# A change to a kernel

A Trainium2 kernel in Tile for eight cores. Each change is traced through the code before it is run; then its result is given, and at the end why.

## The inputs

From the reference program:

~~~python
kernel_name = 'mk_xattn_seq_d1_seqx_r4_64a91f'
~~~

The reference program's inputs, by name, type and shape, before any split over the cores:

~~~text
x: bfloat16 [16, 112, 320]
ctx_2048: bfloat16 [16, 375, 512]
fside_S_0: bfloat16 [112]
L0_xattn_W_q: bfloat16 [320, 320]
L0_xattn_W_k: bfloat16 [512, 320]
L0_xattn_W_v: bfloat16 [512, 320]
L0_xattn_W_k_ip: bfloat16 [512, 320]
L0_xattn_W_v_ip: bfloat16 [512, 320]
L0_xattn_W_out: bfloat16 [320, 320]
L0_xattn_b_out: bfloat16 [320]
~~~

## The kernel

This version passes the check below.

~~~python
from contextlib import ExitStack
from concourse import mybir
from concourse.libnrt import (
    PhysicalAddress,
    get_dma_mask_from_physical,
    logical_to_physical_core_id,
)
F32 = mybir.dt.float32
BF = mybir.dt.bfloat16
ACT = mybir.ActivationFunctionType
ALU = mybir.AluOpType
AX = mybir.AxisListType
ET = mybir.EngineType
S, C, E, H, DH, T, NIP = 112, 320, 512, 20, 16, 371, 4
TB = 124
NT = (124, 124, 123)
VW_ = 21
CH = 4
CW = CH * S
CS = (128, 128, 64)
LSC = 2.0 ** 20
GROUPS = [list(range(8))]
def input_shard_spec():
    b8 = ("core_a", "core_b", "hbm")
    return {"x": (b8, None, None), "ctx_2048": (b8, None, None)}
def kernel(tc, ins, outs):
    nc = tc.nc
    x, ctx, fside = ins["x"], ins["ctx_2048"], ins["fside_S_0"]
    W = {k: ins["L0_xattn_" + k] for k in ("W_q", "W_k", "W_v", "W_k_ip", "W_v_ip", "W_out", "b_out")}
    out = outs[0]
    PE, V, A, G, SP = nc.tensor, nc.vector, nc.scalar, nc.gpsimd, nc.sync
    with ExitStack() as st:
        sb = st.enter_context(tc.sbuf_pool(name="sb", bufs=1))
        ps_s = st.enter_context(tc.psum_pool(name="ps_s", bufs=2))
        ps_q = st.enter_context(tc.psum_pool(name="ps_q", bufs=1))
        ps_y = st.enter_context(tc.psum_pool(name="ps_y", bufs=2))
        ps_m = st.enter_context(tc.psum_pool(name="ps_m", bufs=2))
        ps_r = st.enter_context(tc.psum_pool(name="ps_r", bufs=1))
        def t(shape, dt, name):
            return sb.tile(shape, dt, name=name)
        def bank(kind, shape, dt=F32):
            return {"s": ps_s, "y": ps_y, "m": ps_m, "r": ps_r, "q": ps_q}[kind].tile(shape, dt, name=kind)
        cx = [t([TB, 3, E], BF, f"cx{b}") for b in range(2)]
        ip_sb = t([8, E], BF, "ip_sb")
        wk = t([128, 4, C], BF, "wk")
        wv = t([128, 4, C + 8], BF, "wv")
        wki = t([128, 4, C], BF, "wki")
        wvi = t([128, 4, C], BF, "wvi")
        wq = t([80, 4, C], BF, "wq")
        wo = t([128, 3, C], BF, "wo")
        x_sb = t([S, 2, C], BF, "x_sb")
        bb = t([1, C], BF, "bb")
        fs_b = t([S, 1], BF, "fs_b")
        fs = t([S, 1], F32, "fs")
        wz = t([128, 512], BF, "wz")
        ident = t([128, 128], BF, "ident")
        m8 = t([128, 8], F32, "m8")
        sel = t([128, CH, CH], BF, "sel")
        onr = t([1, S], BF, "onr")
        NPT = 3
        PT = [t([TB, 3, CW + 16], BF, f"PT{i}") for i in range(NPT)]
        PR = [t([TB, 3, CW + 16], BF, f"PR{i}") for i in range(NPT)]
        kT = [t([128, 3, 3 * TB], BF, f"kT{b}") for b in range(2)]
        qb = [t([128, 3, 8, S], BF, f"qb{b}") for b in range(2)]
        va = [t([TB, 3, H, VW_], BF, f"va{b}") for b in range(2)]
        gat = [t([S, 7, C], BF, f"gat{b}") for b in range(2)]
        cT = [t([128, 4, 3 * TB], BF, f"cT{b}") for b in range(2)]
        U = [[t([TB, 3 * TB], BF, f"U{b}{i}") for i in range(3)] for b in range(2)]
        xT = t([80, 4, 2 * S], BF, "xT")
        qT = t([128, 3, 2 * S], BF, "qT")
        ipn = t([8, E], BF, "ipn")
        sq = t([8, E], F32, "sq")
        n2 = t([8, 1], F32, "n2")
        ipT = t([128, 4, 8], BF, "ipT")
        bdk = t([128, 3, 2, 8, 4], BF, "bdk")
        bdv = t([128, 3, 2, 8, 4], BF, "bdv")
        aip = t([S, 2, 80], F32, "aip")
        VWt = [t([80, C], BF, f"VW{b}") for b in range(2)]
        osb = [t([S, C], BF, f"osb{b}") for b in range(2)]
        oview = out.rearrange("(r b) s c -> b s r c", b=2)
        def w512(w):
            return w[:, :].rearrange("(k p) c -> p k c", p=128)
        R, Q = {}, {}
        held = {}
        def setup():
            cv = [ctx[b, 0:372, :].rearrange("(p j) e -> p j e", j=3) for b in range(2)]
            A.preload_act_table_set("natural_log_exp_and_others")
            SP.dma_start(out=cx[0][:, 0, :], in_=cv[0][:, 0, :])
            SP.dma_start(out=cx[0][:, 1:3, :], in_=cv[0][:, 1:3, :])
            SP.dma_start(out=x_sb[:, 0, :], in_=x[0, :, :])
            SP.dma_start(out=wq[:], in_=W["W_q"][:, :].rearrange("(k p) c -> p k c", p=80))
            for b in range(2):
                SP.dma_start(out=ip_sb[4 * b:4 * b + 4, :], in_=ctx[b, 371:375, :])
            SP.dma_start(out=wk[:], in_=w512(W["W_k"]))
            SP.dma_start(out=x_sb[:, 1, :], in_=x[1, :, :])
            SP.dma_start(out=wv[:, :, 0:C], in_=w512(W["W_v"]))
            SP.dma_start(out=cx[1][:], in_=cv[1])
            SP.dma_start(out=wki[:], in_=w512(W["W_k_ip"]))
            SP.dma_start(out=wvi[:], in_=w512(W["W_v_ip"]))
            SP.dma_start(out=wo[:, 0:2, :], in_=W["W_out"][0:256, :].rearrange("(k p) c -> p k c", p=128))
            SP.dma_start(out=wo[0:64, 2, :], in_=W["W_out"][256:320, :])
            V.memset(wz[:], 0.0)
            pz = bank("y", [128, 512])
            for _ in range(4):
                PE.matmul(pz[:], lhsT=wz[:, 0:128], rhs=wz[:], start=True, stop=True)
            G.memset(ident[:], 1.0)
            G.affine_select(out=ident[:], in_=ident[:], pattern=[[-1, 128]], compare_op=ALU.is_equal,
                            fill=0.0, base=0, channel_multiplier=1)
            G.memset(m8[:], DH ** -0.5)
            G.affine_select(out=m8[:], in_=m8[:], pattern=[[-16, 8]], compare_op=ALU.is_ge,
                            fill=0.0, base=0, channel_multiplier=1)
            G.affine_select(out=m8[:], in_=m8[:], pattern=[[16, 8]], compare_op=ALU.is_ge,
                            fill=0.0, base=15, channel_multiplier=-1)
            G.dma_start(out=fs_b[:], in_=fside[:].unsqueeze(1))
            G.dma_start(out=bb[:], in_=W["b_out"][:].unsqueeze(0))
            for i in range(NPT):
                G.memset(PT[i][:, :, CW:CW + 16], 0.0)
                G.memset(PR[i][:, :, CW:CW + 16], 0.0)
            for b in range(2):
                G.memset(va[b][:, :, :, 16:17], 1.0)
                G.memset(kT[b][64:128, 2, :], 0.0)
                G.memset(qb[b][64:128, 2, :, :].bitcast(F32), 0.0)
            G.memset(sel[:], 0.0)
            G.memset(sel[:].rearrange("p a b -> p (a b)")[:, 0:CH * CH:CH + 1], 1.0)
            G.memset(onr[:], 1.0)
            G.memset(gat[0][:].bitcast(F32), 0.0)
            G.memset(gat[1][:].bitcast(F32), 0.0)
            held["cc"] = st.enter_context(tc.collective(replica_groups=GROUPS, shared_outs=[g[:] for g in gat], sems=2))
            G.tensor_copy(out=fs[:], in_=fs_b[:])
        def ctr_half(b, pc, half, js=(0, 1, 2)):
            for j in js:
                for k in (2 * half, 2 * half + 1):
                    PE.transpose(pc[half][:, k % 2, j * TB:(j + 1) * TB], cx[b][:, j, 128 * k:128 * (k + 1)], ident[0:TB, 0:TB])
        def cev(b, pc, half, eng):
            (V.tensor_copy if eng is V else A.copy)(out=cT[b][:, 2 * half:2 * half + 2, :], in_=pc[half][:])
        def xtrans(b, kind="m"):
            bs = slice(b * S, (b + 1) * S)
            px = bank(kind, [80, 4, S], BF)
            for k in range(4):
                PE.transpose(px[:, k, :], x_sb[:, b, 80 * k:80 * k + 80], ident[0:S, 0:S])
            V.tensor_copy(out=xT[:, :, bs], in_=px[:])
        def qproj(b, kind="m"):
            bs = slice(b * S, (b + 1) * S)
            pq = bank(kind, [128, 3, S])
            for i in range(3):
                for k in range(4):
                    PE.matmul(pq[0:CS[i], i, :], lhsT=wq[:, k, 128 * i:128 * i + CS[i]], rhs=xT[:, k, bs],
                              start=k == 0, stop=k == 3)
            A.copy(out=qT[:, 0:2, bs], in_=pq[:, 0:2, :])
            A.copy(out=qT[0:64, 2, bs], in_=pq[0:64, 2, :])
        def qblk(b, i, eng, h0=0, h1=8):
            bs = slice(b * S, (b + 1) * S)
            n = CS[i]
            h1 = min(h1, n // 16)
            eng.tensor_tensor(out=qb[b][0:n, i, h0:h1, :], in0=qT[0:n, i, bs].unsqueeze(1).broadcast_to([n, h1 - h0, S]),
                              in1=m8[0:n, h0:h1].unsqueeze(2).broadcast_to([n, h1 - h0, S]), op=ALU.mult)
        def kproj(b, i, kind="m"):
            pk = bank(kind, [128, 3 * TB])
            for k in range(4):
                PE.matmul(pk[0:CS[i]], lhsT=wk[:, k, 128 * i:128 * i + CS[i]], rhs=cT[b][:, k, :], start=k == 0, stop=k == 3)
            A.copy(out=kT[b][0:CS[i], i, :], in_=pk[0:CS[i]])
        def gram(b, i, kind="m"):
            pg = held["pg", b, i] = bank(kind, [TB, 3 * TB])
            for k in range(4):
                PE.matmul(pg[:, i * TB:], lhsT=cT[b][:, k, i * TB:(i + 1) * TB], rhs=cT[b][:, k, i * TB:], start=k == 0, stop=k == 3)
        def gevac(b, i):
            pg = held["pg", b, i]
            V.tensor_copy(out=U[b][i][:, i * TB:(i + 1) * TB], in_=pg[:, i * TB:(i + 1) * TB])
            if i < 2:
                A.mul(out=U[b][i][:, (i + 1) * TB:], in_=pg[:, (i + 1) * TB:], mul=2.0)
        def gram_(b, i):
            gram(b, i)
            gevac(b, i)
        def vproj(b, j, kind="m"):
            pv = bank(kind, [TB, C + 8])
            for k in range(4):
                PE.matmul(pv[:], lhsT=cT[b][:, k, j * TB:(j + 1) * TB], rhs=wv[:, k, :], start=k == 0, stop=k == 3)
            A.copy(out=va[b][:, j, :, 0:16], in_=pv[:, 0:C].rearrange("p (h d) -> p h d", d=16))
            V.tensor_copy(out=va[b][:, j, :, 17:21], in_=pv[:, C + 4 * b:C + 4 * b + 4].unsqueeze(1).broadcast_to([TB, H, 4]))
        def ip_sq():
            A.activation(out=sq[:], in_=ip_sb[:], func=ACT.Square, accum_out=n2[:])
        def ip_ln():
            V.tensor_scalar(out=n2[:], in0=n2[:], scalar1=1e-24, scalar2=None, op0=ALU.max)
            A.activation(out=n2[:], in_=n2[:], func=ACT.Ln, scale=LSC)
            A.activation(out=n2[:], in_=n2[:], func=ACT.Exp, scale=-0.5)
        def ip_nrm():
            V.tensor_scalar(out=ipn[:], in0=ip_sb[:], scalar1=n2[:], scalar2=0.5 * LSC, op0=ALU.mult, op1=ALU.mult)
        def ip_trans(kind="m"):
            pt = bank(kind, [128, 8, 8], BF)
            for k in range(4):
                PE.transpose(pt[:, k, :], ip_sb[:, 128 * k:128 * (k + 1)], ident[0:8, 0:8])
                PE.transpose(pt[:, 4 + k, :], ipn[:, 128 * k:128 * (k + 1)], ident[0:8, 0:8])
            V.tensor_copy(out=wv[:, :, C:C + 8], in_=pt[:, 4:8, :])
            V.tensor_copy(out=ipT[:], in_=pt[:, 0:4, :])
        def ip_kv(wt, bd, kind="m"):
            pk = bank(kind, [128, 3, 2, 4])
            for i in range(3):
                for k in range(4):
                    PE.matmul(pk[0:CS[i], i], lhsT=wt[:, k, 128 * i:128 * i + CS[i]], rhs=ipT[:, k, :], start=k == 0, stop=k == 3)
            for i in range(3):
                n, nh = CS[i], CS[i] // 16
                V.tensor_tensor(out=bd[0:n, i, :, 0:nh, :], in0=pk[0:n, i].unsqueeze(2).broadcast_to([n, 2, nh, 4]),
                                in1=m8[0:n, 0:nh].unsqueeze(1).unsqueeze(3).broadcast_to([n, 2, nh, 4]), op=ALU.mult)
        def ip_score(b, kind="m"):
            pa = bank(kind, [S, 80])
            for i in range(3):
                n, nh = CS[i], CS[i] // 16
                PE.matmul(pa[:, 32 * i:32 * i + 4 * nh], lhsT=qT[0:n, i, b * S:(b + 1) * S], rhs=bdk[0:n, i, b, 0:nh, :], start=True, stop=True)
            V.tensor_copy(out=aip[:, b, :], in_=pa[:])
        def ip_vw(b, kind="m"):
            pw = bank(kind, [80, C])
            for i in range(3):
                n, nh = CS[i], CS[i] // 16
                PE.matmul(pw[32 * i:32 * i + 4 * nh, :], lhsT=bdv[0:n, i, b, 0:nh, :], rhs=wo[0:n, i, :], start=True, stop=True)
            A.mul(out=VWt[b][:], in_=pw[:], mul=DH ** 0.5)
        def score(b, c, nb, j):
            i, half = c // 2, c % 2
            s_ = bank("s", [128, 512])
            PE.matmul(s_[0:NT[j], 0:CW], lhsT=kT[b][:, i, j * TB:j * TB + NT[j]],
                      rhs=qb[b][:, i, 4 * half:4 * half + 4, :], start=True, stop=True)
            A.activation(out=PT[nb][0:NT[j], j, 0:CW], in_=s_[0:NT[j], 0:CW], func=ACT.Exp)
        def ymul(b, nb, j):
            P_, Q_ = PT[nb], PR[nb]
            y_ = bank("y", [128, 512])
            for i2 in range(j + 1):
                PE.matmul(y_[0:NT[j], 0:CW], lhsT=U[b][i2][0:NT[i2], j * TB:j * TB + NT[j]],
                          rhs=P_[0:NT[i2], i2, 0:CW], start=i2 == 0, stop=i2 == j)
            V.tensor_tensor(out=Q_[0:NT[j], j, 0:CW], in0=y_[0:NT[j], 0:CW], in1=P_[0:NT[j], j, 0:CW], op=ALU.mult)
        def pv_(b, c, nb):
            for hh in range(CH):
                h = CH * c + hh
                for j in range(3):
                    PE.matmul(R[b][:, h * VW_:(h + 1) * VW_], lhsT=PT[nb][0:NT[j], j, hh * S:hh * S + 128],
                              rhs=va[b][0:NT[j], j, h, :], start=j == 0, stop=j == 2)
        def presum(nb):
            Q_ = PR[nb]
            G.tensor_tensor(out=Q_[:, 0, 0:CW], in0=Q_[:, 0, 0:CW], in1=Q_[:, 1, 0:CW], op=ALU.add)
            G.tensor_tensor(out=Q_[0:NT[2], 0, 0:CW], in0=Q_[0:NT[2], 0, 0:CW], in1=Q_[0:NT[2], 2, 0:CW], op=ALU.add)
        def nsq(b, c, nb, js, first=True, last=True):
            for j in js:
                for hh in range(CH):
                    PE.matmul(Q["q"][:, b, CH * c:CH * c + CH], lhsT=PR[nb][0:NT[j], j, hh * S:hh * S + 128], rhs=sel[0:NT[j], hh, :],
                              start=first and j == js[0] and hh == 0, stop=last and j == js[-1] and hh == CH - 1)
        tl = [dict() for _ in range(2)]
        def rview(b):
            return R[b][0:S, 0:420].rearrange("p (h w) -> p h w", w=VW_)
        def tail_r0():
            d = tl[0]
            rs = d["rs"] = t([S, H, VW_], F32, "rs0")
            A.copy(out=rs[:], in_=rview(0))
        def tail_z(b):
            d = tl[b]
            ez = d["ez"] = t([S, H], F32, f"ez{b}")
            rz = d["rz"] = t([S, H], F32, f"rz{b}")
            if b == 0:
                zc = d["rs"][:, :, 16:21]
            else:
                zt = t([S, H, 5], F32, f"zc{b}")
                zc = zt[:]
                V.tensor_copy(out=zc, in_=rview(b)[:, :, 16:21])
            d["z"], d["g"] = zc[:, :, 0], zc[:, :, 1:5]
            V.scalar_tensor_tensor(out=ez[:], in0=d["z"], scalar=1e-24, in1=d["z"], op0=ALU.mult, op1=ALU.mult)
            if b == 0:
                V.reciprocal(out=rz[:], in_=d["z"])
        def tail_a(b):
            d = tl[b]
            rz = d["rz"]
            at = d["at"] = t([S, H, DH], BF, f"at{b}")
            if b == 1:
                V.reciprocal(out=rz[:], in_=d["z"])
            src = rview(b) if b else d["rs"]
            (V if b else G).tensor_tensor(out=at[:], in0=src[:, :, 0:16], in1=rz[:].unsqueeze(2).broadcast_to([S, H, DH]), op=ALU.mult)
        def tail_w(b):
            d = tl[b]
            w_ = d["w"] = t([S, H], F32, f"w{b}")
            V.tensor_tensor(out=w_[:], in0=Q["q"][0:S, b, :], in1=d["ez"][:], op=ALU.max)
        def tail_ln(b):
            w_ = tl[b]["w"]
            A.activation(out=w_[:], in_=w_[:], func=ACT.Ln, scale=LSC)
            A.activation(out=w_[:], in_=w_[:], func=ACT.Exp, scale=-0.5)
        def tail_at(b, kind="m"):
            d = tl[b]
            aT = d["aT"] = t([128, 3, S], BF, f"aT{b}")
            pa = bank(kind, [128, 3, S], BF)
            for i in range(3):
                PE.transpose(pa[0:CS[i], i, :], d["at"][:, 8 * i:8 * i + CS[i] // 16, :], ident[0:S, 0:S])
            A.copy(out=aT[:, 0:2, :], in_=pa[:, 0:2, :])
            A.copy(out=aT[0:64, 2, :], in_=pa[0:64, 2, :])
        def tail_c1(b):
            d = tl[b]
            fu = d["fu"] = t([S, H, 4], F32, f"fu{b}")
            V.tensor_tensor(out=fu[:], in0=d["g"], in1=d["w"][:].unsqueeze(2).broadcast_to([S, H, 4]), op=ALU.mult)
        def tail_c2(b):
            fu = tl[b]["fu"]
            V.tensor_tensor(out=fu[:], in0=fu[:], in1=aip[:, b, :].rearrange("p (h n) -> p h n", n=4), op=ALU.add)
        def tail_c3(b):
            d = tl[b]
            mx = d["mx"] = t([S, H], F32, f"mx{b}")
            V.tensor_reduce(out=mx[:], in_=d["fu"][:], axis=AX.X, op=ALU.max)
        def tail_c4(b):
            d = tl[b]
            fu = d["fu"]
            V.tensor_tensor(out=fu[:], in0=fu[:], in1=d["mx"][:].unsqueeze(2).broadcast_to([S, H, 4]), op=ALU.subtract)
        def tail_ex(b):
            fu = tl[b]["fu"]
            A.activation(out=fu[:], in_=fu[:], func=ACT.Exp)
        def tail_d1(b):
            d = tl[b]
            sm = d["sm"] = t([S, H], F32, f"sm{b}")
            V.tensor_reduce(out=sm[:], in_=d["fu"][:], axis=AX.X, op=ALU.add)
        def tail_d2(b):
            sm = tl[b]["sm"]
            V.reciprocal(out=sm[:], in_=sm[:])
        def tail_d3(b):
            d = tl[b]
            pb = d["pb"] = t([S, H, 4], BF, f"pb{b}")
            V.scalar_tensor_tensor(out=pb[:], in0=d["fu"][:], scalar=fs[:], in1=d["sm"][:].unsqueeze(2).broadcast_to([S, H, 4]),
                                   op0=ALU.mult, op1=ALU.mult)
        def tail_pt(b, kind="m"):
            d = tl[b]
            pp = bank(kind, [80, S], BF)
            PE.transpose(pp[:], d["pb"][:], ident[0:S, 0:S])
            pbT = d["pbT"] = t([80, S], BF, f"pbT{b}")
            V.tensor_copy(out=pbT[:], in_=pp[:])
        def tail_o(b, kind="m"):
            d = tl[b]
            po = d["po"] = bank(kind, [S, C])
            PE.matmul(po[:], lhsT=ident[0:S, 0:S], rhs=x_sb[:, b, :], start=True, stop=False)
            PE.matmul(po[:], lhsT=onr[:], rhs=bb[:], start=False, stop=False)
            for i in range(3):
                PE.matmul(po[:], lhsT=d["aT"][0:CS[i], i, :], rhs=wo[0:CS[i], i, :], start=False, stop=False)
        def tail_e(b):
            d = tl[b]
            po = d["po"]
            PE.matmul(po[:], lhsT=d["pbT"][:], rhs=VWt[b][:], start=False, stop=True)
            if b == 0:
                A.copy(out=osb[b][:], in_=po[:])
            else:
                V.tensor_copy(out=osb[b][:], in_=po[:])
        def send(b):
            cc = held["cc"]
            recv = cc.sems[b]
            for arm in tc.SwitchCoreId([ET.Pool]):
                base = arm.logical - arm.logical % 8
                rank = arm.logical % 8
                phys = [logical_to_physical_core_id(base + r, arm.node_id_4, trn_type="TRN2") for r in range(8)]
                assert phys[rank] == arm.pa.phys
                if rank == 0:
                    cc.wait_entry_barrier(synchronizes=[gat[b][:]])
                    n = sum(bin(get_dma_mask_from_physical(phys[r], phys[0])).count("1") for r in range(1, 8))
                    cc.wait_inc(recv, n, acquire=[gat[b][:]])
                else:
                    pa = PhysicalAddress.from_phys(phys[0], node_id=arm.node_id_4)
                    cc.remote_dma(gat[b][:, rank - 1, :], osb[b][:], remote_sem=recv, pid=pa.pnc, routing_id=pa.rid,
                                  dma_engine_mask=get_dma_mask_from_physical(phys[rank], phys[0]))
            SP.dma_start(out=oview[b][:, 0, :], in_=osb[b][:])
            SP.dma_start(out=oview[b][:, 1:8, :], in_=gat[b][:])
        with tc.manual_schedule(engines={ET.PE, ET.DVE, ET.Activation, ET.Pool, ET.SP}):
            setup()
            pc0 = [bank("s", [128, 2, 3 * TB], BF) for _ in range(2)]
            ctr_half(0, pc0, 0, (0,))
            ctr_half(0, pc0, 1, (0,))
            ctr_half(0, pc0, 0, (1, 2))
            cev(0, pc0, 0, V)
            ctr_half(0, pc0, 1, (1, 2))
            cev(0, pc0, 1, A)
            ip_sq()
            xtrans(0, "m")
            gram(0, 0, "y")
            qproj(0, "m")
            ip_ln()
            qblk(0, 0, V, 0, 4)
            gevac(0, 0)
            ip_nrm()
            kproj(0, 0, "r")
            gram(0, 1, "y")
            gram(0, 2, "q")
            xtrans(1, "m")
            gevac(0, 1)
            gevac(0, 2)
            score(0, 0, 0, 0)
            score(0, 0, 0, 1)
            qproj(1, "y")
            qblk(0, 0, V, 4, 8)
            ip_trans("q")
            kproj(0, 1, "m")
            score(0, 0, 0, 2)
            vproj(0, 0, "r")
            for i in range(3):
                qblk(1, i, G)
            vproj(0, 1, "m")
            qblk(0, 1, V)
            vproj(0, 2, "y")
            def f_ct1(half):
                if half == 0:
                    held["pc"] = [bank("m", [128, 2, 3 * TB], BF) for i in range(2)]
                ctr_half(1, held["pc"], half)
                cev(1, held["pc"], half, (V, A)[half])
            fill = {
                (0, 1): lambda: qblk(0, 2, V),
                (1, 0): lambda: f_ct1(0),
                (1, 2): lambda: f_ct1(1),
                (1, 3): lambda: kproj(0, 2),
                (2, 0): lambda: kproj(1, 0),
                (2, 2): lambda: gram_(1, 0),
                (3, 0): lambda: gram_(1, 1),
                (3, 2): lambda: gram_(1, 2),
                (3, 3): lambda: vproj(1, 0),
                (4, 0): lambda: vproj(1, 1),
                (4, 2): lambda: vproj(1, 2),
                (4, 3): tail_r0,
                (5, 0): lambda: kproj(1, 1),
                (5, 1): lambda: (tail_z(0), tail_a(0)),
                (5, 2): lambda: ip_kv(wki, bdk),
                (5, 3): lambda: ip_score(0),
                (6, 0): lambda: (tail_w(0), kproj(1, 2)),
                (6, 1): lambda: tail_ln(0),
                (6, 2): lambda: (tail_c1(0), ip_kv(wvi, bdv)),
                (6, 3): lambda: tail_c2(0),
                (7, 0): lambda: (tail_c3(0), ip_score(1)),
                (7, 1): lambda: tail_c4(0),
                (7, 2): lambda: (tail_at(0), tail_ex(0)),
                (7, 3): lambda: tail_d1(0),
                (8, 0): lambda: (ip_vw(0), tail_d2(0)),
                (8, 1): lambda: tail_d3(0),
                (8, 3): lambda: tail_pt(0),
            }
            Q["q"] = bank("q", [128, 2, H])
            seq = [(b, c) for b in range(2) for c in range(5)]
            for n, (b, c) in enumerate(seq):
                nb = n % NPT
                last = n + 1 == len(seq)
                def slot(k):
                    if (n, k) in fill:
                        fill[n, k]()
                def nxt(j):
                    if not last:
                        score(*seq[n + 1], (n + 1) % NPT, j)
                if c == 0:
                    R[b] = bank("r", [128, 512])
                ymul(b, nb, 0)
                nxt(0)
                slot(0)
                ymul(b, nb, 1)
                slot(1)
                nxt(1)
                if not last:
                    pv_(b, c, nb)
                    slot(2)
                    nxt(2)
                    ymul(b, nb, 2)
                if n > 0:
                    b0, c0 = seq[n - 1]
                    nsq(b0, c0, (n - 1) % NPT, (0,))
                if not last:
                    presum(nb)
                    slot(3)
            ymul(1, nb, 2)
            nsq(1, 4, nb, (0, 1), last=False)
            pv_(1, 4, nb)
            tail_z(1)
            nsq(1, 4, nb, (2,), first=False)
            tail_w(1)
            tail_ln(1)
            tail_o(0)
            tail_e(0)
            send(0)
            tail_a(1)
            ip_vw(1)
            tail_at(1)
            tail_c1(1)
            tail_c2(1)
            tail_c3(1)
            tail_c4(1)
            tail_ex(1)
            tail_o(1)
            tail_d1(1)
            tail_d2(1)
            tail_d3(1)
            tail_pt(1)
            tail_e(1)
            send(1)
~~~

## The check

Each version is built for the chip and then run in the instruction-level simulator with its race detector on. The run must end, and the outputs must be finite and agree with the reference within bounds. A version can fail by a data race, a semaphore race, a deadlock, NaN or inf, wrong values, a read of memory that it has not written, or a refusal by the build. The simulator fills memory that was never written with NaN and refuses most reads of bytes that still belong to an earlier tile. Tile gives a tile its slot at its first write; tiles of one tag take their slots in the order in which the code first writes them, while other ready work may be reordered; a deadlock over slots is found when the kernel is built. The race detector takes semaphore waits and drains, with what follows from them, as order. Queue order serves between TensorE's matmuls and transposes, except in the row-tile case below; on another engine it does not order a compute instruction's write after an earlier compute instruction's read, whatever the distance. It also counts as data races, when nothing orders them, two engines on one PSUM bank and 32-partition quadrant, reads included; two matmuls from different row tiles of one tiling mode into one bank and quadrant; and two Pool instructions in which different Q7 cores both read or both write the same 16 partitions, the cores being counted from each operand's start partition. A wait on an engine's compute instruction covers its earlier compute instructions. Most reads of SBUF or PSUM bytes last written under another tensor's name are refused, padding included.

## Change 1, to the kernel above

~~~diff
--- before.py
+++ after.py
@@ -32,14 +32,12 @@
     with ExitStack() as st:
         sb = st.enter_context(tc.sbuf_pool(name="sb", bufs=1))
         ps_s = st.enter_context(tc.psum_pool(name="ps_s", bufs=2))
-        ps_q = st.enter_context(tc.psum_pool(name="ps_q", bufs=1))
-        ps_y = st.enter_context(tc.psum_pool(name="ps_y", bufs=2))
-        ps_m = st.enter_context(tc.psum_pool(name="ps_m", bufs=2))
+        ps_y = st.enter_context(tc.psum_pool(name="ps_y", bufs=3))
         ps_r = st.enter_context(tc.psum_pool(name="ps_r", bufs=1))
         def t(shape, dt, name):
             return sb.tile(shape, dt, name=name)
         def bank(kind, shape, dt=F32):
-            return {"s": ps_s, "y": ps_y, "m": ps_m, "r": ps_r, "q": ps_q}[kind].tile(shape, dt, name=kind)
+            return {"s": ps_s, "y": ps_y, "r": ps_r}[kind].tile(shape, dt, name=kind)
         cx = [t([TB, 3, E], BF, f"cx{b}") for b in range(2)]
         ip_sb = t([8, E], BF, "ip_sb")
         wk = t([128, 4, C], BF, "wk")
@@ -55,13 +53,14 @@
         wz = t([128, 512], BF, "wz")
         ident = t([128, 128], BF, "ident")
         m8 = t([128, 8], F32, "m8")
+        m2 = t([128, 2], F32, "m2")
         sel = t([128, CH, CH], BF, "sel")
         onr = t([1, S], BF, "onr")
-        NPT = 3
+        NPT, NPR = 4, 3
         PT = [t([TB, 3, CW + 16], BF, f"PT{i}") for i in range(NPT)]
-        PR = [t([TB, 3, CW + 16], BF, f"PR{i}") for i in range(NPT)]
-        kT = [t([128, 3, 3 * TB], BF, f"kT{b}") for b in range(2)]
-        qb = [t([128, 3, 8, S], BF, f"qb{b}") for b in range(2)]
+        PR = [t([TB, 3, CW + 16], BF, f"PR{i}") for i in range(NPR)]
+        kT = [t([128, 3, 3 * TB + 4], BF, f"kT{b}") for b in range(2)]
+        qb = [t([128, 3, 2, S], BF, f"qb{b}") for b in range(2)]
         va = [t([TB, 3, H, VW_], BF, f"va{b}") for b in range(2)]
         gat = [t([S, 7, C], BF, f"gat{b}") for b in range(2)]
         cT = [t([128, 4, 3 * TB], BF, f"cT{b}") for b in range(2)]
@@ -74,13 +73,19 @@
         ipT = t([128, 4, 8], BF, "ipT")
         bdk = t([128, 3, 2, 8, 4], BF, "bdk")
         bdv = t([128, 3, 2, 8, 4], BF, "bdv")
+        nsv = t([S, 2, H], F32, "nsv")
+        rs = [t([S, H, VW_], F32, f"rs{b}") for b in range(2)]
+        ez = [t([S, H], F32, f"ez{b}") for b in range(2)]
+        rz = [t([S, H], F32, f"rz{b}") for b in range(2)]
+        at = [t([S, H, DH], BF, f"at{b}") for b in range(2)]
+        aT = [t([128, 3, S], BF, f"aT{b}") for b in range(2)]
         aip = t([S, 2, 80], F32, "aip")
         VWt = [t([80, C], BF, f"VW{b}") for b in range(2)]
         osb = [t([S, C], BF, f"osb{b}") for b in range(2)]
         oview = out.rearrange("(r b) s c -> b s r c", b=2)
         def w512(w):
             return w[:, :].rearrange("(k p) c -> p k c", p=128)
-        R, Q = {}, {}
+        R = {}
         held = {}
         def setup():
             cv = [ctx[b, 0:372, :].rearrange("(p j) e -> p j e", j=3) for b in range(2)]
@@ -111,15 +116,14 @@
                             fill=0.0, base=0, channel_multiplier=1)
             G.affine_select(out=m8[:], in_=m8[:], pattern=[[16, 8]], compare_op=ALU.is_ge,
                             fill=0.0, base=15, channel_multiplier=-1)
+            V.tensor_reduce(out=m2[:], in_=m8[:].rearrange("p (k s) -> p s k", s=2), axis=AX.X, op=ALU.add)
             G.dma_start(out=fs_b[:], in_=fside[:].unsqueeze(1))
             G.dma_start(out=bb[:], in_=W["b_out"][:].unsqueeze(0))
-            for i in range(NPT):
-                G.memset(PT[i][:, :, CW:CW + 16], 0.0)
-                G.memset(PR[i][:, :, CW:CW + 16], 0.0)
+            for p_ in PT + PR:
+                G.memset(p_[:, :, CW:CW + 16], 0.0)
             for b in range(2):
                 G.memset(va[b][:, :, :, 16:17], 1.0)
-                G.memset(kT[b][64:128, 2, :], 0.0)
-                G.memset(qb[b][64:128, 2, :, :].bitcast(F32), 0.0)
+                G.memset(kT[b][:, :, 3 * TB:], 0.0)
             G.memset(sel[:], 0.0)
             G.memset(sel[:].rearrange("p a b -> p (a b)")[:, 0:CH * CH:CH + 1], 1.0)
             G.memset(onr[:], 1.0)
@@ -133,13 +137,13 @@
                     PE.transpose(pc[half][:, k % 2, j * TB:(j + 1) * TB], cx[b][:, j, 128 * k:128 * (k + 1)], ident[0:TB, 0:TB])
         def cev(b, pc, half, eng):
             (V.tensor_copy if eng is V else A.copy)(out=cT[b][:, 2 * half:2 * half + 2, :], in_=pc[half][:])
-        def xtrans(b, kind="m"):
+        def xtrans(b, kind="y"):
             bs = slice(b * S, (b + 1) * S)
             px = bank(kind, [80, 4, S], BF)
             for k in range(4):
                 PE.transpose(px[:, k, :], x_sb[:, b, 80 * k:80 * k + 80], ident[0:S, 0:S])
             V.tensor_copy(out=xT[:, :, bs], in_=px[:])
-        def qproj(b, kind="m"):
+        def qproj(b, kind="y"):
             bs = slice(b * S, (b + 1) * S)
             pq = bank(kind, [128, 3, S])
             for i in range(3):
@@ -148,18 +152,17 @@
                               start=k == 0, stop=k == 3)
             A.copy(out=qT[:, 0:2, bs], in_=pq[:, 0:2, :])
             A.copy(out=qT[0:64, 2, bs], in_=pq[0:64, 2, :])
-        def qblk(b, i, eng, h0=0, h1=8):
+        def qblk(b, eng, i0, i1):
             bs = slice(b * S, (b + 1) * S)
-            n = CS[i]
-            h1 = min(h1, n // 16)
-            eng.tensor_tensor(out=qb[b][0:n, i, h0:h1, :], in0=qT[0:n, i, bs].unsqueeze(1).broadcast_to([n, h1 - h0, S]),
-                              in1=m8[0:n, h0:h1].unsqueeze(2).broadcast_to([n, h1 - h0, S]), op=ALU.mult)
-        def kproj(b, i, kind="m"):
+            n, m = CS[i0], i1 - i0
+            eng.tensor_tensor(out=qb[b][0:n, i0:i1], in0=qT[0:n, i0:i1, bs].unsqueeze(2).broadcast_to([n, m, 2, S]),
+                              in1=m2[0:n, :].unsqueeze(1).unsqueeze(3).broadcast_to([n, m, 2, S]), op=ALU.mult)
+        def kproj(b, i, kind="y"):
             pk = bank(kind, [128, 3 * TB])
             for k in range(4):
                 PE.matmul(pk[0:CS[i]], lhsT=wk[:, k, 128 * i:128 * i + CS[i]], rhs=cT[b][:, k, :], start=k == 0, stop=k == 3)
-            A.copy(out=kT[b][0:CS[i], i, :], in_=pk[0:CS[i]])
-        def gram(b, i, kind="m"):
+            A.copy(out=kT[b][0:CS[i], i, 0:3 * TB], in_=pk[0:CS[i]])
+        def gram(b, i, kind="y"):
             pg = held["pg", b, i] = bank(kind, [TB, 3 * TB])
             for k in range(4):
                 PE.matmul(pg[:, i * TB:], lhsT=cT[b][:, k, i * TB:(i + 1) * TB], rhs=cT[b][:, k, i * TB:], start=k == 0, stop=k == 3)
@@ -171,7 +174,7 @@
         def gram_(b, i):
             gram(b, i)
             gevac(b, i)
-        def vproj(b, j, kind="m"):
+        def vproj(b, j, kind="y"):
             pv = bank(kind, [TB, C + 8])
             for k in range(4):
                 PE.matmul(pv[:], lhsT=cT[b][:, k, j * TB:(j + 1) * TB], rhs=wv[:, k, :], start=k == 0, stop=k == 3)
@@ -185,14 +188,14 @@
             A.activation(out=n2[:], in_=n2[:], func=ACT.Exp, scale=-0.5)
         def ip_nrm():
             V.tensor_scalar(out=ipn[:], in0=ip_sb[:], scalar1=n2[:], scalar2=0.5 * LSC, op0=ALU.mult, op1=ALU.mult)
-        def ip_trans(kind="m"):
+        def ip_trans(kind="y"):
             pt = bank(kind, [128, 8, 8], BF)
             for k in range(4):
                 PE.transpose(pt[:, k, :], ip_sb[:, 128 * k:128 * (k + 1)], ident[0:8, 0:8])
                 PE.transpose(pt[:, 4 + k, :], ipn[:, 128 * k:128 * (k + 1)], ident[0:8, 0:8])
             V.tensor_copy(out=wv[:, :, C:C + 8], in_=pt[:, 4:8, :])
             V.tensor_copy(out=ipT[:], in_=pt[:, 0:4, :])
-        def ip_kv(wt, bd, kind="m"):
+        def ip_kv(wt, bd, kind="y"):
             pk = bank(kind, [128, 3, 2, 4])
             for i in range(3):
                 for k in range(4):
@@ -201,95 +204,95 @@
                 n, nh = CS[i], CS[i] // 16
                 V.tensor_tensor(out=bd[0:n, i, :, 0:nh, :], in0=pk[0:n, i].unsqueeze(2).broadcast_to([n, 2, nh, 4]),
                                 in1=m8[0:n, 0:nh].unsqueeze(1).unsqueeze(3).broadcast_to([n, 2, nh, 4]), op=ALU.mult)
-        def ip_score(b, kind="m"):
+        def ip_score(b, kind="y"):
             pa = bank(kind, [S, 80])
             for i in range(3):
                 n, nh = CS[i], CS[i] // 16
                 PE.matmul(pa[:, 32 * i:32 * i + 4 * nh], lhsT=qT[0:n, i, b * S:(b + 1) * S], rhs=bdk[0:n, i, b, 0:nh, :], start=True, stop=True)
             V.tensor_copy(out=aip[:, b, :], in_=pa[:])
-        def ip_vw(b, kind="m"):
+        def ip_vw(b, kind="y"):
             pw = bank(kind, [80, C])
             for i in range(3):
                 n, nh = CS[i], CS[i] // 16
                 PE.matmul(pw[32 * i:32 * i + 4 * nh, :], lhsT=bdv[0:n, i, b, 0:nh, :], rhs=wo[0:n, i, :], start=True, stop=True)
             A.mul(out=VWt[b][:], in_=pw[:], mul=DH ** 0.5)
-        def score(b, c, nb, j):
-            i, half = c // 2, c % 2
-            s_ = bank("s", [128, 512])
-            PE.matmul(s_[0:NT[j], 0:CW], lhsT=kT[b][:, i, j * TB:j * TB + NT[j]],
-                      rhs=qb[b][:, i, 4 * half:4 * half + 4, :], start=True, stop=True)
-            A.activation(out=PT[nb][0:NT[j], j, 0:CW], in_=s_[0:NT[j], 0:CW], func=ACT.Exp)
-        def ymul(b, nb, j):
-            P_, Q_ = PT[nb], PR[nb]
-            y_ = bank("y", [128, 512])
+        seq = [(b, c) for b in range(2) for c in range(5)]
+        def score(ns, js):
+            tiles = {n: bank("s", [128, 2, 512]) for n in ns}
+            for j in js:
+                o = (j - js[0]) * 2 * S
+                for n in ns:
+                    b, c = seq[n]
+                    for p in range(2):
+                        r = 64 * (c % 2) + 32 * p
+                        PE.matmul(tiles[n][:, p, o:o + 2 * S], lhsT=kT[b][r:r + 32, c // 2, j * TB:j * TB + 128],
+                                  rhs=qb[b][r:r + 32, c // 2, :, :], start=True, stop=True)
+            for n in ns:
+                for j in js:
+                    o = (j - js[0]) * 2 * S
+                    A.activation(out=PT[n % NPT][0:NT[j], j, 0:CW].rearrange("p (a f) -> p a f", a=2),
+                                 in_=tiles[n][0:NT[j], :, o:o + 2 * S], func=ACT.Exp)
+        def ymul(n, j, kind="y"):
+            b, c = seq[n]
+            P_, Q_ = PT[n % NPT], PR[n % NPR]
+            y_ = bank(kind, [128, 512])
             for i2 in range(j + 1):
                 PE.matmul(y_[0:NT[j], 0:CW], lhsT=U[b][i2][0:NT[i2], j * TB:j * TB + NT[j]],
                           rhs=P_[0:NT[i2], i2, 0:CW], start=i2 == 0, stop=i2 == j)
             V.tensor_tensor(out=Q_[0:NT[j], j, 0:CW], in0=y_[0:NT[j], 0:CW], in1=P_[0:NT[j], j, 0:CW], op=ALU.mult)
-        def pv_(b, c, nb):
+        def pv_(n):
+            b, c = seq[n]
             for hh in range(CH):
                 h = CH * c + hh
                 for j in range(3):
-                    PE.matmul(R[b][:, h * VW_:(h + 1) * VW_], lhsT=PT[nb][0:NT[j], j, hh * S:hh * S + 128],
+                    PE.matmul(R[b][:, h * VW_:(h + 1) * VW_], lhsT=PT[n % NPT][0:NT[j], j, hh * S:hh * S + 128],
                               rhs=va[b][0:NT[j], j, h, :], start=j == 0, stop=j == 2)
-        def presum(nb):
-            Q_ = PR[nb]
+        def presum(n):
+            Q_ = PR[n % NPR]
             G.tensor_tensor(out=Q_[:, 0, 0:CW], in0=Q_[:, 0, 0:CW], in1=Q_[:, 1, 0:CW], op=ALU.add)
             G.tensor_tensor(out=Q_[0:NT[2], 0, 0:CW], in0=Q_[0:NT[2], 0, 0:CW], in1=Q_[0:NT[2], 2, 0:CW], op=ALU.add)
-        def nsq(b, c, nb, js, first=True, last=True):
+        def nsq(n, js, first=True, last=True):
+            if first:
+                held["q"] = bank("y", [128, CH])
             for j in js:
                 for hh in range(CH):
-                    PE.matmul(Q["q"][:, b, CH * c:CH * c + CH], lhsT=PR[nb][0:NT[j], j, hh * S:hh * S + 128], rhs=sel[0:NT[j], hh, :],
+                    PE.matmul(held["q"][:], lhsT=PR[n % NPR][0:NT[j], j, hh * S:hh * S + 128], rhs=sel[0:NT[j], hh, :],
                               start=first and j == js[0] and hh == 0, stop=last and j == js[-1] and hh == CH - 1)
+        def nsq_out(n):
+            b, c = seq[n]
+            V.tensor_copy(out=nsv[:, b, CH * c:CH * c + CH], in_=held["q"][0:S, :])
         tl = [dict() for _ in range(2)]
-        def rview(b):
-            return R[b][0:S, 0:420].rearrange("p (h w) -> p h w", w=VW_)
-        def tail_r0():
-            d = tl[0]
-            rs = d["rs"] = t([S, H, VW_], F32, "rs0")
-            A.copy(out=rs[:], in_=rview(0))
-        def tail_z(b):
-            d = tl[b]
-            ez = d["ez"] = t([S, H], F32, f"ez{b}")
-            rz = d["rz"] = t([S, H], F32, f"rz{b}")
-            if b == 0:
-                zc = d["rs"][:, :, 16:21]
-            else:
-                zt = t([S, H, 5], F32, f"zc{b}")
-                zc = zt[:]
-                V.tensor_copy(out=zc, in_=rview(b)[:, :, 16:21])
-            d["z"], d["g"] = zc[:, :, 0], zc[:, :, 1:5]
-            V.scalar_tensor_tensor(out=ez[:], in0=d["z"], scalar=1e-24, in1=d["z"], op0=ALU.mult, op1=ALU.mult)
-            if b == 0:
-                V.reciprocal(out=rz[:], in_=d["z"])
-        def tail_a(b):
-            d = tl[b]
-            rz = d["rz"]
-            at = d["at"] = t([S, H, DH], BF, f"at{b}")
-            if b == 1:
-                V.reciprocal(out=rz[:], in_=d["z"])
-            src = rview(b) if b else d["rs"]
-            (V if b else G).tensor_tensor(out=at[:], in0=src[:, :, 0:16], in1=rz[:].unsqueeze(2).broadcast_to([S, H, DH]), op=ALU.mult)
-        def tail_w(b):
-            d = tl[b]
-            w_ = d["w"] = t([S, H], F32, f"w{b}")
-            V.tensor_tensor(out=w_[:], in0=Q["q"][0:S, b, :], in1=d["ez"][:], op=ALU.max)
+        def tail_r(b, h0, h1):
+            A.copy(out=rs[b][:, h0:h1], in_=R[b][0:S, h0 * VW_:h1 * VW_].rearrange("p (h w) -> p h w", w=VW_))
+        def tail_ez(b, h0, h1):
+            z = rs[b][:, h0:h1, 16]
+            V.scalar_tensor_tensor(out=ez[b][:, h0:h1], in0=z, scalar=1e-24, in1=z, op0=ALU.mult, op1=ALU.mult)
+        def tail_rz(b, h0, h1):
+            V.reciprocal(out=rz[b][:, h0:h1], in_=rs[b][:, h0:h1, 16])
+        def tail_a(b, h0, h1, eng):
+            eng.tensor_tensor(out=at[b][:, h0:h1], in0=rs[b][:, h0:h1, 0:16],
+                              in1=rz[b][:, h0:h1].unsqueeze(2).broadcast_to([S, h1 - h0, DH]), op=ALU.mult)
+        def tail_w(b, h0, h1, src):
+            d = tl[b]
+            if "w" not in d:
+                d["w"] = t([S, H], F32, f"w{b}")
+            V.tensor_tensor(out=d["w"][:, h0:h1], in0=src, in1=ez[b][:, h0:h1], op=ALU.max)
         def tail_ln(b):
             w_ = tl[b]["w"]
             A.activation(out=w_[:], in_=w_[:], func=ACT.Ln, scale=LSC)
             A.activation(out=w_[:], in_=w_[:], func=ACT.Exp, scale=-0.5)
-        def tail_at(b, kind="m"):
-            d = tl[b]
-            aT = d["aT"] = t([128, 3, S], BF, f"aT{b}")
-            pa = bank(kind, [128, 3, S], BF)
-            for i in range(3):
-                PE.transpose(pa[0:CS[i], i, :], d["at"][:, 8 * i:8 * i + CS[i] // 16, :], ident[0:S, 0:S])
-            A.copy(out=aT[:, 0:2, :], in_=pa[:, 0:2, :])
-            A.copy(out=aT[0:64, 2, :], in_=pa[0:64, 2, :])
+        def tail_at(b, i0, i1):
+            pa = bank("y", [128, 3, S], BF)
+            for i in range(i0, i1):
+                PE.transpose(pa[0:CS[i], i, :], at[b][:, 8 * i:8 * i + CS[i] // 16, :], ident[0:S, 0:S])
+            if i0 == 0:
+                A.copy(out=aT[b][:, 0:2, :], in_=pa[:, 0:2, :])
+            if i1 == 3:
+                A.copy(out=aT[b][0:64, 2, :], in_=pa[0:64, 2, :])
         def tail_c1(b):
             d = tl[b]
             fu = d["fu"] = t([S, H, 4], F32, f"fu{b}")
-            V.tensor_tensor(out=fu[:], in0=d["g"], in1=d["w"][:].unsqueeze(2).broadcast_to([S, H, 4]), op=ALU.mult)
+            V.tensor_tensor(out=fu[:], in0=rs[b][:, :, 17:21], in1=d["w"][:].unsqueeze(2).broadcast_to([S, H, 4]), op=ALU.mult)
         def tail_c2(b):
             fu = tl[b]["fu"]
             V.tensor_tensor(out=fu[:], in0=fu[:], in1=aip[:, b, :].rearrange("p (h n) -> p h n", n=4), op=ALU.add)
@@ -316,19 +319,19 @@
             pb = d["pb"] = t([S, H, 4], BF, f"pb{b}")
             V.scalar_tensor_tensor(out=pb[:], in0=d["fu"][:], scalar=fs[:], in1=d["sm"][:].unsqueeze(2).broadcast_to([S, H, 4]),
                                    op0=ALU.mult, op1=ALU.mult)
-        def tail_pt(b, kind="m"):
+        def tail_pt(b, kind="y"):
             d = tl[b]
             pp = bank(kind, [80, S], BF)
             PE.transpose(pp[:], d["pb"][:], ident[0:S, 0:S])
             pbT = d["pbT"] = t([80, S], BF, f"pbT{b}")
             V.tensor_copy(out=pbT[:], in_=pp[:])
-        def tail_o(b, kind="m"):
-            d = tl[b]
-            po = d["po"] = bank(kind, [S, C])
+        def tail_o(b):
+            po = tl[b]["po"] = bank("s", [S, C])
             PE.matmul(po[:], lhsT=ident[0:S, 0:S], rhs=x_sb[:, b, :], start=True, stop=False)
             PE.matmul(po[:], lhsT=onr[:], rhs=bb[:], start=False, stop=False)
-            for i in range(3):
-                PE.matmul(po[:], lhsT=d["aT"][0:CS[i], i, :], rhs=wo[0:CS[i], i, :], start=False, stop=False)
+        def tail_oa(b, i0, i1):
+            for i in range(i0, i1):
+                PE.matmul(tl[b]["po"][:], lhsT=aT[b][0:CS[i], i, :], rhs=wo[0:CS[i], i, :], start=False, stop=False)
         def tail_e(b):
             d = tl[b]
             po = d["po"]
@@ -357,7 +360,8 @@
             SP.dma_start(out=oview[b][:, 1:8, :], in_=gat[b][:])
         with tc.manual_schedule(engines={ET.PE, ET.DVE, ET.Activation, ET.Pool, ET.SP}):
             setup()
-            pc0 = [bank("s", [128, 2, 3 * TB], BF) for _ in range(2)]
+            pt = bank("s", [128, 2, 1024], BF)
+            pc0 = [pt[:, h_, 0:6 * TB].rearrange("p (k f) -> p k f", k=2) for h_ in range(2)]
             ctr_half(0, pc0, 0, (0,))
             ctr_half(0, pc0, 1, (0,))
             ctr_half(0, pc0, 0, (1, 2))
@@ -365,115 +369,119 @@
             ctr_half(0, pc0, 1, (1, 2))
             cev(0, pc0, 1, A)
             ip_sq()
-            xtrans(0, "m")
-            gram(0, 0, "y")
-            qproj(0, "m")
+            xtrans(0)
+            gram(0, 0)
+            qproj(0)
             ip_ln()
-            qblk(0, 0, V, 0, 4)
+            qblk(0, V, 0, 2)
+            kproj(0, 0, "r")
             gevac(0, 0)
             ip_nrm()
-            kproj(0, 0, "r")
-            gram(0, 1, "y")
-            gram(0, 2, "q")
-            xtrans(1, "m")
+            gram(0, 1)
+            gram(0, 2)
+            xtrans(1)
             gevac(0, 1)
             gevac(0, 2)
-            score(0, 0, 0, 0)
-            score(0, 0, 0, 1)
-            qproj(1, "y")
-            qblk(0, 0, V, 4, 8)
-            ip_trans("q")
-            kproj(0, 1, "m")
-            score(0, 0, 0, 2)
+            qproj(1)
+            score((0, 1), (0, 1))
+            qblk(0, V, 2, 3)
+            ip_trans()
+            qblk(1, G, 0, 2)
+            qblk(1, G, 2, 3)
             vproj(0, 0, "r")
-            for i in range(3):
-                qblk(1, i, G)
-            vproj(0, 1, "m")
-            qblk(0, 1, V)
-            vproj(0, 2, "y")
+            vproj(0, 1)
+            vproj(0, 2)
+            score((0, 1), (2,))
             def f_ct1(half):
                 if half == 0:
-                    held["pc"] = [bank("m", [128, 2, 3 * TB], BF) for i in range(2)]
+                    held["pc"] = [bank("y", [128, 2, 3 * TB], BF) for i in range(2)]
                 ctr_half(1, held["pc"], half)
                 cev(1, held["pc"], half, (V, A)[half])
             fill = {
-                (0, 1): lambda: qblk(0, 2, V),
-                (1, 0): lambda: f_ct1(0),
-                (1, 2): lambda: f_ct1(1),
-                (1, 3): lambda: kproj(0, 2),
-                (2, 0): lambda: kproj(1, 0),
-                (2, 2): lambda: gram_(1, 0),
-                (3, 0): lambda: gram_(1, 1),
-                (3, 2): lambda: gram_(1, 2),
-                (3, 3): lambda: vproj(1, 0),
-                (4, 0): lambda: vproj(1, 1),
+                (0, 0): lambda: kproj(0, 1),
+                (0, 2): lambda: f_ct1(0),
+                (0, 3): lambda: f_ct1(1),
+                (1, 0): lambda: score((2, 3), (0, 1)),
+                (1, 1): lambda: kproj(0, 2),
+                (1, 2): lambda: kproj(1, 0),
+                (1, 3): lambda: score((2, 3), (2,)),
+                (2, 0): lambda: gram_(1, 0),
+                (2, 2): lambda: gram_(1, 1),
+                (3, 0): lambda: (score((4,), (0, 1)), score((4,), (2,))),
+                (3, 1): lambda: gram_(1, 2),
+                (3, 2): lambda: vproj(1, 0),
+                (4, 0): lambda: score((5, 6), (0, 1)),
+                (4, 1): lambda: vproj(1, 1),
                 (4, 2): lambda: vproj(1, 2),
-                (4, 3): tail_r0,
+                (4, 3): lambda: (tail_r(0, 0, 20), score((5, 6), (2,))),
                 (5, 0): lambda: kproj(1, 1),
-                (5, 1): lambda: (tail_z(0), tail_a(0)),
+                (5, 1): lambda: (tail_ez(0, 0, 20), tail_rz(0, 0, 20), tail_a(0, 0, 20, G)),
                 (5, 2): lambda: ip_kv(wki, bdk),
                 (5, 3): lambda: ip_score(0),
-                (6, 0): lambda: (tail_w(0), kproj(1, 2)),
-                (6, 1): lambda: tail_ln(0),
+                (6, 0): lambda: (tail_w(0, 0, 20, nsv[:, 0, :]), score((7, 8), (0, 1))),
+                (6, 1): lambda: (tail_ln(0), kproj(1, 2)),
                 (6, 2): lambda: (tail_c1(0), ip_kv(wvi, bdv)),
-                (6, 3): lambda: tail_c2(0),
+                (6, 3): lambda: (tail_c2(0), score((7, 8), (2,))),
                 (7, 0): lambda: (tail_c3(0), ip_score(1)),
                 (7, 1): lambda: tail_c4(0),
-                (7, 2): lambda: (tail_at(0), tail_ex(0)),
+                (7, 2): lambda: (tail_at(0, 0, 3), tail_ex(0)),
                 (7, 3): lambda: tail_d1(0),
-                (8, 0): lambda: (ip_vw(0), tail_d2(0)),
+                (8, 0): lambda: (score((9,), (0, 1)), score((9,), (2,)), tail_d2(0)),
                 (8, 1): lambda: tail_d3(0),
-                (8, 3): lambda: tail_pt(0),
+                (8, 2): lambda: ip_vw(0),
+                (8, 3): lambda: (tail_pt(0), tail_r(1, 0, 16)),
             }
-            Q["q"] = bank("q", [128, 2, H])
-            seq = [(b, c) for b in range(2) for c in range(5)]
-            for n, (b, c) in enumerate(seq):
-                nb = n % NPT
-                last = n + 1 == len(seq)
+            for n in range(9):
                 def slot(k):
                     if (n, k) in fill:
                         fill[n, k]()
-                def nxt(j):
-                    if not last:
-                        score(*seq[n + 1], (n + 1) % NPT, j)
-                if c == 0:
-                    R[b] = bank("r", [128, 512])
-                ymul(b, nb, 0)
-                nxt(0)
+                if n % 5 == 0:
+                    R[n // 5] = bank("r", [128, 512])
+                ymul(n, 0)
                 slot(0)
-                ymul(b, nb, 1)
+                ymul(n, 1)
                 slot(1)
-                nxt(1)
-                if not last:
-                    pv_(b, c, nb)
-                    slot(2)
-                    nxt(2)
-                    ymul(b, nb, 2)
+                pv_(n)
+                slot(2)
+                ymul(n, 2)
                 if n > 0:
-                    b0, c0 = seq[n - 1]
-                    nsq(b0, c0, (n - 1) % NPT, (0,))
-                if not last:
-                    presum(nb)
-                    slot(3)
-            ymul(1, nb, 2)
-            nsq(1, 4, nb, (0, 1), last=False)
-            pv_(1, 4, nb)
-            tail_z(1)
-            nsq(1, 4, nb, (2,), first=False)
-            tail_w(1)
+                    nsq(n - 1, (0,))
+                    nsq_out(n - 1)
+                presum(n)
+                slot(3)
+            ymul(9, 0)
+            tail_ez(1, 0, 16)
+            tail_rz(1, 0, 16)
+            tail_a(1, 0, 16, G)
+            ymul(9, 1)
+            tail_o(1)
+            ymul(9, 2)
+            pv_(9)
+            tail_r(1, 16, 20)
+            nsq(8, (0,))
+            nsq_out(8)
+            tail_w(1, 0, 16, nsv[:, 1, 0:16])
+            tail_at(1, 0, 2)
+            nsq(9, (0, 1), last=False)
+            nsq(9, (2,), first=False)
+            tail_ez(1, 16, 20)
+            tail_w(1, 16, 20, held["q"][0:S, :])
             tail_ln(1)
-            tail_o(0)
-            tail_e(0)
-            send(0)
-            tail_a(1)
             ip_vw(1)
-            tail_at(1)
+            tail_rz(1, 16, 20)
+            tail_a(1, 16, 20, V)
+            tail_oa(1, 0, 2)
+            tail_at(1, 2, 3)
             tail_c1(1)
             tail_c2(1)
             tail_c3(1)
             tail_c4(1)
             tail_ex(1)
-            tail_o(1)
+            tail_o(0)
+            tail_oa(0, 0, 3)
+            tail_e(0)
+            send(0)
+            tail_oa(1, 2, 3)
             tail_d1(1)
             tail_d2(1)
             tail_d3(1)
~~~

### Trace

1. The hunks, in order.
- Pools: `ps_q` and `ps_m` go, `ps_y` gets bufs=3, and `bank` knows s, y and r only.
- Buffers: `m2` is new. NPT becomes 4 and NPR 3, `kT` is 376 columns wide, and `qb` is [128,3,2,S].
- New persistent tiles: `nsv`, `rs`, `ez`, `rz`, `at`, `aT`.
- Setup: a DVE reduce makes `m2`. All PT and PR pads and the `kT` pad columns are memset. The memsets of rows 64:128 of `kT` and `qb` go.
- Helpers: defaults become "y", `qblk` uses `m2`, and `kproj` writes 0:372.
- `score`: 32-row matmuls into two-bank tiles, with one Exp over both banks.
- `ymul`, `pv_`, `presum` and `nsq` are indexed by n. `nsq` takes a y bank, emptied by `nsq_out`.
- Tail: split by head ranges, with `po` in pool s and `tail_oa` split off.
- Schedule: `pt` replaces two s tiles, and there are a new fill table and end sequence.

2. PSUM space. A score tile [128,2,512] F32 is 4096 B, or two banks. `pt`, [128,2,1024] BF, is also 4096 B. The pools take s 2x2=4, y 3 and r 1, eight banks in all. The Trainium skill's PSUM page gives eight per partition, so it fits exactly. In SBUF, `qb` shrinks by 8064 B (2 x 4032), while PT adds 2784 B and `rs[1]` 1680 B, so the net is lower.

3. Does the query mask still choose the right head? `m8[p,h]` is 0.25 where p//16==h. "p (k s) -> p s k" with s=2 sums h=2k+s, so m2[p,s] is 0.25 where (p//16)%2==s. Score rows start at r=64*(c%2)+32*p. Within them, s picks row block 16s, which is head 8(c//2)+4(c%2)+2p+s = 4c+2p+s. The Exp output view "p (a f)" puts p at column 224p and s at 112s, so hh=2p+s. `pv_` reads `hh*S`, and the two agree.

4. Operand bounds of `score`. For lhsT at j=2, columns 248:376 end exactly at 3*TB+4. Columns 372:376 come from `G.memset(kT[b][:, :, 3 * TB:], 0.0)`, the rest from `kproj`. At j=0, columns 124:128 are real values of the next block, and their output rows 124:127 are never read by the Exp (0:NT[j]). For c=4 the rows are 0:32 and 32:64 of i=2, which `kproj` and `qblk(…,2,3)` both write with n=64. Rows 64:128 of i=2 are therefore never read, and the removed memsets are not missed. Output columns are 0:224 and 224:448, inside a bank.

5. Do different row tiles meet in one bank? n=0 uses row 0 into bank (tile0,0) and row 32 into (tile0,1). n=1 uses rows 64 and 96 into tile1's banks. j=1 repeats the same row in the same bank. On slot reuse, say by `score((0,1),(2,))`, the earlier tile was read by Exp over both banks. The new matmul waits on those ACT reads, which themselves waited on the matmuls. `tail_o` reuses s slots under the same release. The rule on row tiles is kept. Start partitions 0/32/64/96 are the legal ones in the TensorE page of the Trainium skill.

6. has_written in shared banks. Each score matmul is a complete start/stop group, so clearing the bits for the bank loses no open sum. `pv_(9)` starts groups in R[1] after heads 0..15 are finished, and their data stays. `nsq` has its own bank with one open group. For n=9 that group spans two calls with no other write to its bank. `po` for b=1 stays open across other banks' work only.

7. Which scores precede which uses?

| n | kproj | score | first use |
|---|---|---|---|
| 0,1 | (0,0) before loop | before loop | ymul(0) |
| 2,3 | slot (0,0) | (1,0),(1,3) | ymul(2,0) |
| 4 | (1,1) | (3,0) | ymul(4,0) |
| 5,6 | (1,2) | (4,0),(4,3) | ymul(5,0) |
| 7,8 | (5,0) | (6,0),(6,3) | ymul(7,0) |
| 9 | (6,1) | (8,0) | ymul(9,0) |

`cT[1]` is complete after (0,3), before kproj(1,0) at (1,2). U[1] comes from (2,0), (2,2) and (3,1), va[1] from (3,2), (4,1) and (4,2). Every one is earlier than n=5.

8. Ring overwrite. PT[n%4]: n=4 takes PT0 at (3,0), after pv_(0). n=5,6 take PT1,2 after pv_(2), n=7,8 take PT3,0 at (6,0) after pv_(4), and n=9 takes PT1 at (8,0) after pv_(5). PR[n%3]: ymul(9) writes PR0, last read by nsq(6) at n=7. Tile adds the waits, and each needed reader is earlier in code.

9. Can the y ring lock? At qproj(0) the live tiles are px, gram(0,0) and pq, three. kproj(0,0) uses r. gram(0,1), gram(0,2) and xtrans(1) make three, with gevac(0,0) already emitted. The two `pc` tiles are asked for at (0,2), but the second is first written at (0,3), after ymul(0,2). A slot is taken at the first write, so no slot is held early. At the end, q for n=9 is read by `tail_w(1,16,20,…)` before ip_vw asks for a bank. In pool s, po1 and po0 take two slots once the n=9 scores are exponentiated, and nothing later asks for one. In pool r, R[1] is first written by pv_(5), after `tail_r(0,0,20)`.

10. `pt` views. Each half is 744 BF elements in a 1024-element bank. The transposes write 124 elements at offsets k*372+j*124, all even, so pairs fall in whole words. DVE reads bank 0, ACT bank 1.

11. Tail data. `nsv[:,0,:]` is filled by nsq_out(0..4), the last at n=5, before tail_w(0) at (6,0). For b=1, columns 0:16 are filled by n=5..8 before the tail_w that reads them, and heads 16:20 come straight from PSUM with `ez` in SBUF as the other operand, so only one PSUM input. `tail_r(1,0,16)` follows pv_(8). `tail_r(1,16,20)` follows pv_(9), and the tracker orders the ACT read and PE write of that bank. `tail_at(1,0,2)` reads heads 0..15 of `at[1]`, written by Pool. `tail_at(1,2,3)` reads 16..19, written by DVE after `tail_rz(1,16,20)`. Each `aT` part is written before the `tail_oa` call that reads it.

12. Legality. Pool's qblk and tail_a touch SBUF only, all from partition 0, so cores keep their own partitions. qblk has three free dimensions, as many as `ip_kv`. The Exp reads two PSUM banks in one instruction, which the advanced-details page of the Trainium skill allows on TRN2.

13. Does the moved `send(0)` starve Pool? Its wait on rank 0 sits in Pool's queue. Pool's last compute is `tail_a(1,0,16,G)`, before it, and the later tail_a is on DVE. Only send(1) follows. Its semaphore is separate and every rank reaches both sends in the same order.

14. Weighing. No step left a fault. The riskiest new access is the 32-row matmul pair into a two-bank tile. `tiles[n][:, p, o:o+2 * S]` closes it, since p selects both the row tile and the bank. The leftover risk lies in exact bank use and the many reordered slots. The forecast is a pass.

Verdict before the run: it passes the check (chance of passing: 86 in 100).

### Result

The version passed the check.

## Why change 1 passed

A near version read memory that it had not written, or went out of bounds:

~~~text
concourse.bass_interp.WorkerFailure: Worker process crashed during simulation: 1 (exit code 1), 2 (exit code 1), 3 (exit code 1), 4 (exit code 1), 5 (exit code 1), 6 (exit code 1), 7 (exit code 1), 8 (exit code 1)
Worker 1 raised RuntimeError: Attempt to read data for sbuf tensor m8_121 (id: 21) accessed memory that's uninitialized
(The other workers' errors are in this exception's `raised`, and on stderr.)
~~~

From that version to this one:

~~~diff
--- before.py
+++ after.py
@@ -106,5 +106,4 @@
             SP.dma_start(out=wo[0:64, 2, :], in_=W["W_out"][256:320, :])
             V.memset(wz[:], 0.0)
-            V.tensor_reduce(out=m2[:], in_=m8[:].rearrange("p (k s) -> p s k", s=2), axis=AX.X, op=ALU.add)
             pz = bank("y", [128, 512])
             for _ in range(4):
@@ -118,4 +117,5 @@
             G.affine_select(out=m8[:], in_=m8[:], pattern=[[16, 8]], compare_op=ALU.is_ge,
                             fill=0.0, base=15, channel_multiplier=-1)
+            V.tensor_reduce(out=m2[:], in_=m8[:].rearrange("p (k s) -> p s k", s=2), axis=AX.X, op=ALU.add)
             G.dma_start(out=fs_b[:], in_=fside[:].unsqueeze(1))
             G.dma_start(out=bb[:], in_=W["b_out"][:].unsqueeze(0))
~~~

`V.tensor_reduce(out=m2[:], in_=m8[:]...)` reads `m8` on the Vector engine, while `m8` is built on Pool by `G.memset(m8[:], DH ** -0.5)` and two `G.affine_select` calls. The passing version emits the reduce after all three, so Tile finds earlier writers of those bytes and adds the cross-engine wait. `m2` then carries 0.25 where (p//16)%2 equals its column, the head mask that `qblk` multiplies in.

The near version emits the same reduce after `V.memset(wz[:], 0.0)`, ahead of `G.memset(m8[:]...)` in code. At that point no write to `m8` has been recorded, so no wait can be made. Its run stopped with "sbuf tensor m8_121 ... accessed memory that's uninitialized". The message names the tensor, not the instruction. The reader is the reduce: it is the only line that moved, every other read of `m8` follows the writes in both versions, and the version with the reduce after them passed.

The deciding rule comes from the code, the language's dependency tracking and the message: Tile orders a read after writes that precede it in code, and it does not move a read behind a later write. The other risks close as well: banks total 4+3+1=8, each bank of a score tile is written from one row tile only, and each `kproj` precedes its `score`.

The trace in hindsight. Steps 2, 5, 7 and 9 carried the forecast: eight banks, one row tile per bank, projections before scores, and y slots that free up. Step 3 derived the values of `m2` but never asked whether `m8` is written before the reduce, the place where the near version broke. Step 13 is false if it means `cc.wait_inc`: "Its wait on rank 0 sits in Pool's queue". By default `cc.wait_inc` executes nothing and holds no engine; later accesses to `gat[b]` on this core wait, here the output DMA. The remaining numbers recount correctly, 8064, 2784 and 1680 B among them. The pass settles, for the simulator, the row tiles and the slot order. Chip behaviour was not run.

To carry over. When a change adds a tile computed in setup from another setup tile, check that the new read stands in the code after every write of its source, since Tile's dependencies follow code order and cannot wait on a later write.
